# First version of a two-phase raw-semaphore kernel: layernorm with split-precision gated feed-forward and query projection, then 16-token-block attention with output projection

A Trainium2 kernel in raw Bass, reviewed for correctness before it was run.

## The reference

~~~python
import numpy as np
import jax
import jax.numpy as jnp
def _softmax(x, axis=-1):
    return jax.nn.softmax(x, axis=axis)
def _gelu(x):
    return jax.nn.gelu(x, approximate=True)
def _silu(x):
    return jax.nn.silu(x)
def _sigmoid(x):
    return jax.nn.sigmoid(x)
def _layernorm(x, axis=-1, eps=1e-05):
    m = jnp.mean(x, axis=axis, keepdims=True)
    v = jnp.var(x, axis=axis, keepdims=True)
    return (x - m) / jnp.sqrt(v + eps)
def _scatter_add(tgt, idx, src, axis=0):
    return tgt.at[idx].add(src)
def _segment_sum(src, seg, n):
    return jax.ops.segment_sum(src, seg, n)
kernel_name = 'mk_prb_d1_jaxref_r8_ec6bf3'
def setup_inputs(seed: int=0):
    np.random.seed(seed)
    _w = jnp.asarray
    def _L0_attn_setup():
        import jax, jax.numpy as jnp
        import numpy as np
        import math
        EMB = 128
        HEADS = 16
        B, S = (2, 256)
        key = jax.random.key(seed)
        k_x, k_wq, k_bq, k_wu, k_bu = jax.random.split(key, 5)
        lim = 1.0 / math.sqrt(EMB)
        x = jax.random.normal(k_x, (B, S, EMB), dtype=jnp.float32)
        wq = jax.random.uniform(k_wq, (EMB, EMB), jnp.float32, -lim, lim)
        bq = jax.random.uniform(k_bq, (EMB,), jnp.float32, -lim, lim)
        wu = jax.random.uniform(k_wu, (EMB, EMB), jnp.float32, -lim, lim)
        bu = jax.random.uniform(k_bu, (EMB,), jnp.float32, -lim, lim)
        return {'x': x, 'wq': wq, 'bq': bq, 'wu': wu, 'bu': bu}
    _L0_attn_in = _L0_attn_setup()
    def _L0_ffn_setup():
        import jax, jax.numpy as jnp
        import numpy as np
        D_IN, D_HID = (128, 512)
        def _ternary(key, shape):
            return jax.random.randint(key, shape, -1, 2).astype(jnp.float32)
        def _tlin(x, w, s):
            return jnp.einsum('bsi,oi->bso', x, w) * s
        key = jax.random.key(seed)
        ks = jax.random.split(key, 12)
        inv = lambda fan: 1.0 / np.sqrt(fan).astype(np.float32)
        return {'x': jax.random.normal(ks[0], (4, 256, D_IN), dtype=jnp.float32), 'w1_w': _ternary(ks[1], (D_HID, D_IN)), 'w1_s': jax.random.uniform(ks[2], (D_HID,), dtype=jnp.float32) * inv(D_IN), 'w2_w': _ternary(ks[3], (D_HID, D_IN)), 'w2_s': jax.random.uniform(ks[4], (D_HID,), dtype=jnp.float32) * inv(D_IN), 'h1_w': _ternary(ks[5], (D_HID, D_HID)), 'h1_s': jax.random.uniform(ks[6], (D_HID,), dtype=jnp.float32) * inv(D_HID), 'h2_w': _ternary(ks[7], (D_HID, D_HID)), 'h2_s': jax.random.uniform(ks[8], (D_HID,), dtype=jnp.float32) * inv(D_HID), 'w3_w': _ternary(ks[9], (D_IN, D_HID)), 'w3_s': jax.random.uniform(ks[10], (D_IN,), dtype=jnp.float32) * inv(D_HID)}
    _L0_ffn_in = _L0_ffn_setup()
    _d = {'L0_attn_x': _L0_attn_in['x'], 'L0_attn_wq': _L0_attn_in['wq'], 'L0_attn_bq': _L0_attn_in['bq'], 'L0_attn_wu': _L0_attn_in['wu'], 'L0_attn_bu': _L0_attn_in['bu'], 'L0_ffn_w1_w': _L0_ffn_in['w1_w'], 'L0_ffn_w1_s': _L0_ffn_in['w1_s'], 'L0_ffn_w2_w': _L0_ffn_in['w2_w'], 'L0_ffn_w2_s': _L0_ffn_in['w2_s'], 'L0_ffn_h1_w': _L0_ffn_in['h1_w'], 'L0_ffn_h1_s': _L0_ffn_in['h1_s'], 'L0_ffn_h2_w': _L0_ffn_in['h2_w'], 'L0_ffn_h2_s': _L0_ffn_in['h2_s'], 'L0_ffn_w3_w': _L0_ffn_in['w3_w'], 'L0_ffn_w3_s': _L0_ffn_in['w3_s']}
    _x0 = _d['L0_attn_x']
    _d['L0_attn_x'] = jax.random.normal(jax.random.fold_in(jax.random.key(seed), 1), (32, 256, 128), dtype=_x0.dtype)
    del _x0
    return _d
def reference(L0_attn_x, L0_attn_wq, L0_attn_bq, L0_attn_wu, L0_attn_bu, L0_ffn_w1_w, L0_ffn_w1_s, L0_ffn_w2_w, L0_ffn_w2_s, L0_ffn_h1_w, L0_ffn_h1_s, L0_ffn_h2_w, L0_ffn_h2_s, L0_ffn_w3_w, L0_ffn_w3_s):
    def _L0_attn_ref(x, wq, bq, wu, bu):
        import jax, jax.numpy as jnp
        import numpy as np
        import math
        EMB = 128
        HEADS = 16
        B, S = (2, 256)
        b, s, emb = x.shape
        hd = emb // HEADS
        q = jnp.einsum('bse,oe->bso', x, wq) + bq
        qh = q.reshape(HEADS, b, s, hd)
        kh = qh
        vh = qh
        scale = 1.0 / math.sqrt(emb)
        scores = jnp.einsum('hbqd,hbkd->hbqk', qh, kh) * scale
        attn = jax.nn.softmax(scores, axis=-1)
        out = jnp.einsum('hbqk,hbkd->hbqd', attn, vh)
        out = out.reshape(b, s, emb)
        return jnp.einsum('bse,oe->bso', out, wu) + bu
    def _L0_ffn_ref(x, w1_w, w1_s, w2_w, w2_s, h1_w, h1_s, h2_w, h2_s, w3_w, w3_s):
        import jax, jax.numpy as jnp
        import numpy as np
        D_IN, D_HID = (128, 512)
        def _ternary(key, shape):
            return jax.random.randint(key, shape, -1, 2).astype(jnp.float32)
        def _tlin(x, w, s):
            return jnp.einsum('bsi,oi->bso', x, w) * s
        h = jax.nn.silu(_tlin(x, w1_w, w1_s)) * _tlin(x, w2_w, w2_s)
        h = jax.nn.gelu(_tlin(h, h1_w, h1_s), approximate=False)
        h = jax.nn.gelu(_tlin(h, h2_w, h2_s), approximate=False)
        return _tlin(h, w3_w, w3_s)
    x = L0_attn_x
    xn = _layernorm(x, axis=-1)
    x = x + _L0_attn_ref(xn, L0_attn_wq, L0_attn_bq, L0_attn_wu, L0_attn_bu) + _L0_ffn_ref(xn, L0_ffn_w1_w, L0_ffn_w1_s, L0_ffn_w2_w, L0_ffn_w2_s, L0_ffn_h1_w, L0_ffn_h1_s, L0_ffn_h2_w, L0_ffn_h2_s, L0_ffn_w3_w, L0_ffn_w3_s)
    return x
_drawn_inputs = setup_inputs
def setup_inputs(seed=0):
    import zlib
    import numpy as np
    out = dict(_drawn_inputs(seed))
    spreads = {}
    factors = {}
    for name, (base, spread) in spreads.items():
        noise = np.random.default_rng([zlib.crc32(name.encode()), seed]).standard_normal(out[name].shape)
        drawn = base * np.exp(spread * noise) if base else spread * noise
        out[name] = jnp.asarray(drawn.astype(out[name].dtype))
    for name, factor in factors.items():
        out[name] = (out[name] * factor).astype(out[name].dtype)
    return out
~~~

## The kernel

A first version; none has passed the check yet.

The first block normalises tokens, transposes them and runs the ternary feed-forward as fp32r high and low products, using the weights' low parts only if a flag finds them non-zero. It also writes the query projection to DRAM as three bf16 parts. The second block treats each run of 16 tokens as one 256-position head, computes transposed scores from six part products, and takes row maxima through the symmetry of scores whose keys equal the queries. It feeds the negated maxima back as three extra contraction rows, then exponentiates, multiplies by values with a ones column, normalises, projects and adds into `y_sum`. Five engines run as a software pipeline over hand-counted semaphores, with initial credits standing for free buffers.

~~~python
from contextlib import ExitStack
import numpy as np
import concourse.bass as bass
from concourse import mybir
from concourse.alu_op_type import AluOpType as ALU
F32 = mybir.dt.float32
F32R = mybir.dt.float32r
BF16 = mybir.dt.bfloat16
I32 = mybir.dt.int32
ACT = mybir.ActivationFunctionType
AX = mybir.AxisListType
BATCH, SEQ, EMB, HID = 32, 256, 128, 512
TOKENS = BATCH * SEQ
P = 128
HEADS = 16
HD = EMB // HEADS
NJ = EMB // HD
HEAD_TOK = SEQ // NJ
POS = SEQ
EPS = 1e-5
SCORE_SCALE = 1.0 / float(np.sqrt(EMB))
TT = 512
SUB = TT // P
KB = HID // P
PAIRS = TOKENS // (2 * TT)
HF_RING = 4
OPS = 3 * 2 * KB
FF_SLOTS = 3
W1, W2, H1, H2 = 0, HID, 2 * HID, (2 + KB) * HID
W3 = H2 + KB * HID
WQ = W3 + KB * P
WCOLS = WQ + P
AT = 256
NB = AT // HEAD_TOK
A_TILES = TOKENS // AT
COLG = 4
GROUPS = NB // COLG
NBUF = 4
CHUNKS = POS // P
ROWS = 6 * HD
PARTS_OF_KEYS, PARTS_OF_QUERIES = (0, 0, 0, 1, 1, 2), (0, 1, 2, 0, 1, 0)
PV_ROWS = 32
LOADS = ((0, 0, 1), (1, 0, 1), (2, 0, 2), (4, 1, 2)), ((0, 0, 3), (3, 0, 2), (5, 0, 1))
KEYS_LOADED, QUERIES_LOADED = 16 * len(LOADS[0]), 16 * len(LOADS[1])
def block_of(k):
    return COLG * (k % COLG) + k // COLG
def wait_alone(engine, semaphore, value, passed):
    engine.wait_ge(semaphore, value)
    engine.sem_inc(passed, 1)
def feed_forward(nc, io, mem, sem):
    ps_ff, ps_prep = mem["ps_ff"], mem["ps_prep"]
    w_hi, w_lo, h_hi, h_lo = mem["w_hi"], mem["w_lo"], mem["h_hi"], mem["h_lo"]
    hf, silu_out, y_sum = mem["hf"], mem["silu_out"], mem["y_sum"]
    x_nat, xn_nat, xn_hi, xn_lo = mem["x_nat"], mem["xn_nat"], mem["xn_hi"], mem["xn_lo"]
    q_full, q_rest, q_part = mem["q_full"], mem["q_rest"], mem["q_part"]
    stats, moments, var_eps, rstd = mem["stats"], mem["moments"], mem["var_eps"], mem["rstd"]
    scales, bias_q = mem["scales"], mem["bias_q"]
    FREE = 2
    def slot_is_free(pe, p, j):
        before, pair = (j - FF_SLOTS, p) if j >= FF_SLOTS else (j - FF_SLOTS + 18, p - 1)
        if before < 8:
            pe.wait_ge(sem["gated"], FREE + 8 * pair + before + 1)
        elif before < 16:
            pe.wait_ge(sem["gelu_full"], 16 + 16 * pair + 2 * (before - 8) + 2)
        else:
            pe.wait_ge(sem["ff_added"], FREE + 2 * pair + before - 16 + 1)
    def h_ready(pe, p, k):
        pe.wait_ge(sem["h_hi_done"], HF_RING + OPS * p + k)
        pe.wait_ge(sem["h_lo_done"], HF_RING + OPS * p + k)
    with nc.Block() as block:
        @block.sync
        def _(sp):
            def load_x(u, pair, first):
                if not first:
                    wait_alone(sp, sem["sub_normed"], 2 * SUB * pair, sem["sp_passed"])
                src = io["x"].rearrange("(n s p) e -> p n s e", p=P, s=SUB)
                if first:
                    src = src[:, u]
                else:
                    src = src[:, bass.ds(2 * pair + u, 1)].rearrange("p o s e -> p (o s) e")
                sp.dma_start(x_nat[:, u], src).then_inc(sem[f"x_loaded{u}"], 16)
            for u in range(2):
                load_x(u, 0, True)
            staged = y_sum[:, TOKENS - WCOLS:]
            for n, (name, at, blocks, cols) in enumerate((("w1", W1, 1, HID), ("w2", W2, 1, HID), ("h1", H1, KB, HID),
                                                          ("h2", H2, KB, HID), ("w3", W3, KB, P), ("wq", WQ, 1, P))):
                to = staged[:, at:at + blocks * cols].rearrange("p (b c) -> p b c", c=cols)
                sp.dma_start(to, io[name].rearrange("(b p) c -> p b c", p=P)).then_inc(sem["w_loaded"], 16)
            wait_alone(sp, sem["w_split"], 2, sem["sp_passed"])
            half = TOKENS // 2
            sp.dma_start(y_sum[:, half:], io["xT"][:, half:]).then_inc(sem["xT_loaded"], 16)
            def store_q(u, pair):
                wait_alone(sp, sem["q_third"], 2 * pair + u + 1, sem["sp_passed"])
                to = io["q_parts"][:, :, bass.ds((2 * pair + u) * TT, TT)].rearrange("c f t -> f c t")
                sp.dma_start(to, q_part[:, u]).then_inc(sem[f"q_stored{u}"], 16)
            for u in range(2):
                store_q(u, 0)
            with sp.Fori(0, PAIRS - 1) as p:
                for u in range(2):
                    load_x(u, p + 1, False)
                for u in range(2):
                    store_q(u, p + 1)
            for u in range(2):
                wait_alone(sp, sem[f"q_stored{u}"], 16 + 16 * PAIRS, sem["sp_passed"])
        @block.gpsimd
        def _(pool):
            pool.dma_start(mem["ident"][:], io["ident"]).then_inc(sem["small_loaded"], 16)
            for n, name in enumerate(("w1s", "w2s", "h1s", "h2s")):
                pool.dma_start(scales[:, n * KB:(n + 1) * KB], io[name]).then_inc(sem["small_loaded"], 16)
            pool.dma_start(scales[:, 4 * KB:4 * KB + 1], io["w3s"]).then_inc(sem["small_loaded"], 16)
            pool.dma_start(bias_q[:], io["bq"]).then_inc(sem["small_loaded"], 16)
            pool.dma_start(y_sum[:, :TOKENS // 4], io["xT"][:, :TOKENS // 4]).then_inc(sem["xT_first"], 16)
            wait_alone(pool, sem["w_split"], 2, sem["pool_passed"])
            pool.dma_start(y_sum[:, TOKENS // 4:TOKENS // 2], io["xT"][:, TOKENS // 4:TOKENS // 2]).then_inc(sem["xT_second"], 16)
            pool.memset(mem["minus_half"][:], -0.5).then_inc(sem["const_set"], 1)
            wait_alone(pool, sem["const_set"], 1, sem["pool_passed"])
            def inverse_deviation(pair):
                wait_alone(pool, sem["var_ready"], pair + 1, sem["pool_passed"])
                nc.gpsimd.tensor_tensor(rstd[:], var_eps[:], mem["minus_half"][:], ALU.pow).then_inc(sem["rstd_ready"], 1)
            def q_remainders(pair):
                for u in range(2):
                    wait_alone(pool, sem["q_first"], 2 * pair + u + 1, sem["pool_passed"])
                    nc.gpsimd.tensor_tensor(q_rest[:, u], q_full[:, u], q_part[:, u, 0], ALU.subtract).then_inc(sem["q_rest_ready"], 1)
                for u in range(2):
                    wait_alone(pool, sem["q_second"], 2 * pair + u + 1, sem["pool_passed"])
                    nc.gpsimd.tensor_tensor(q_part[:, u, 2], q_rest[:, u], q_part[:, u, 1], ALU.subtract).then_inc(sem["q_third"], 1)
            inverse_deviation(0)
            q_remainders(0)
            with pool.Fori(0, PAIRS - 1) as p:
                inverse_deviation(p + 1)
                q_remainders(p + 1)
        @block.vector
        def _(dve):
            staged = y_sum[:, TOKENS - WCOLS:]
            dve.sem_inc(sem["gated"], FREE)
            dve.sem_inc(sem["ff_added"], FREE)
            dve.sem_inc(sem["h_lo_done"], HF_RING)
            dve.memset(mem["ones"][:], 1.0).then_inc(sem["const_set"], 2)
            dve.wait_ge(sem["w_loaded"], 6 * 16)
            dve.wait_ge(sem["w_hi_done"], 1)
            nc.vector.tensor_tensor(w_lo[:], staged, w_hi[:].bitcast(F32), ALU.subtract).then_inc(sem["w_split"], 2)
            dve.wait_ge(sem["w_split"], 2)
            nc.vector.tensor_reduce(out=mem["lo_max"][:], in_=w_lo[:, :WQ].bitcast(F32), axis=AX.X, op=ALU.max,
                                    apply_absolute_value=True).then_inc(sem["lo_max_ready"], 1)
            dve.wait_ge(sem["lo_sum_ready"], 1)
            nc.vector.tensor_scalar(mem["flag"][:], ps_prep[0:1, 0, 0:1], 0.0, None, ALU.not_equal).then_inc(sem["flag_ready"], 1)
            def norm_inputs(pair):
                for u in range(2):
                    dve.wait_ge(sem[f"x_loaded{u}"], 16 * (pair + 1))
                    for s in range(SUB):
                        nc.vector.bn_stats(out=stats[:, u * SUB + s], in_=x_nat[:, u, s]).then_inc(sem["stats_done"], 1)
                for n in range(2 * SUB):
                    if n == 0:
                        wait_alone(dve, sem["stats_done"], 2 * SUB * (pair + 1), sem["dve_passed"])
                    nc.vector.bn_aggr(out=moments[:, n], in_=stats[:, n]).then_inc(sem["moments_done"], 1)
                dve.wait_ge(sem["moments_done"], 2 * SUB * (pair + 1))
                nc.vector.tensor_scalar(var_eps[:], moments[:, :, 1], EPS, None, ALU.add).then_inc(sem["var_ready"], 1)
                dve.wait_ge(sem["rstd_ready"], pair + 1)
                dve.wait_ge(sem["transposed"], 2 + 2 * pair)
                for n in range(2 * SUB):
                    u, s = n // SUB, n % SUB
                    nc.vector.tensor_scalar(xn_nat[:, u, s], x_nat[:, u, s], moments[:, n, 0:1], rstd[:, n:n + 1],
                                            ALU.subtract, ALU.mult).then_inc(sem["sub_normed"], 1)
            def lo_part(p, k, layer, u, b):
                if layer == 0:
                    dve.wait_ge(sem["gated"], FREE + 8 * p + k + 1)
                else:
                    dve.wait_ge(sem["gelu_full"], 16 + 16 * p + (k - 8) + 1)
                dve.wait_ge(sem["h_hi_done"], HF_RING + OPS * p + k + 1)
                nc.vector.tensor_tensor(h_lo[:, layer % 2, u, b], hf[:, k % HF_RING], h_hi[:, layer % 2, u, b].bitcast(F32),
                                        ALU.subtract).then_inc(sem["h_lo_done"], 1)
            def xn_low(pair):
                for u in range(2):
                    dve.wait_ge(sem["xn_hi_done"], 2 * pair + u + 1)
                    nc.vector.tensor_tensor(xn_lo[:, u], ps_prep[:, u], xn_hi[:, u].bitcast(F32), ALU.subtract).then_inc(sem["xn_lo_done"], 1)
            def pair_of_tiles(p, more):
                for u in range(2):
                    for b in range(KB):
                        k, slot = KB * u + b, (KB * u + b) % FF_SLOTS
                        dve.wait_ge(sem["silu_done"], FREE + 8 * p + k + 1)
                        dve.wait_ge(sem["h_hi_done"], OPS * p + k + 1)
                        dve.wait_ge(sem["h_lo_done"], OPS * p + k + 1)
                        nc.vector.scalar_tensor_tensor(out=hf[:, k % HF_RING], in0=ps_ff[:, slot, 1], scalar=scales[:, KB + b:KB + b + 1],
                                                       in1=silu_out[:, k % 2], op0=ALU.mult, op1=ALU.mult).then_inc(sem["gated"], 1)
                        lo_part(p, k, 0, u, b)
                if more:
                    norm_inputs(p + 1)
                for u in range(2):
                    for b in range(KB):
                        lo_part(p, 8 + KB * u + b, 1, u, b)
                if more:
                    xn_low(p + 1)
                for u in range(2):
                    for b in range(KB):
                        lo_part(p, 16 + KB * u + b, 2, u, b)
                if more:
                    q_seconds(p + 1)
                for u in range(2):
                    slot = (16 + u) % FF_SLOTS
                    dve.wait_ge(sem["down_done"], 2 * p + u + 1)
                    to = y_sum[:, bass.ds((2 * p + u) * TT, TT)]
                    nc.vector.scalar_tensor_tensor(out=to, in0=ps_ff[:, slot, 0], scalar=scales[:, 4 * KB:4 * KB + 1], in1=to,
                                                   op0=ALU.mult, op1=ALU.add).then_inc(sem["ff_added"], 1)
            def q_seconds(pair):
                for u in range(2):
                    dve.wait_ge(sem["q_rest_ready"], 2 * pair + u + 1)
                    nc.vector.tensor_copy(q_part[:, u, 1], q_rest[:, u]).then_inc(sem["q_second"], 1)
            norm_inputs(0)
            xn_low(0)
            q_seconds(0)
            dve.wait_ge(sem["small_loaded"], 7 * 16)
            dve.wait_ge(sem["xT_first"], 16)
            dve.wait_ge(sem["xT_second"], 16)
            dve.wait_ge(sem["xT_loaded"], 16)
            with dve.Fori(0, PAIRS - 1) as p:
                pair_of_tiles(p, True)
            pair_of_tiles(PAIRS - 1, False)
        @block.scalar
        def _(act):
            act.sem_inc(sem["gelu_full"], 16)
            act.sem_inc(sem["h_hi_done"], HF_RING)
            act.sem_inc(sem["silu_done"], FREE)
            for u in range(2):
                act.sem_inc(sem[f"q_stored{u}"], 16)
            act.wait_ge(sem["w_loaded"], 6 * 16)
            nc.scalar.activation(w_hi[:], y_sum[:, TOKENS - WCOLS:], ACT.Identity).then_inc(sem["w_hi_done"], 1)
            act.wait_ge(sem["small_loaded"], 7 * 16)
            def xn_high(pair):
                for u in range(2):
                    act.wait_ge(sem["transposed"], 2 + 2 * pair + u + 1)
                    nc.scalar.activation(xn_hi[:, u], ps_prep[:, u], ACT.Identity).then_inc(sem["xn_hi_done"], 1)
            def q_out(pair):
                for u in range(2):
                    act.wait_ge(sem["q_product"], 2 * pair + u + 1)
                    act.wait_ge(sem[f"q_stored{u}"], 16 + 16 * pair)
                    nc.scalar.activation(q_full[:, u], ps_prep[:, u], ACT.Identity, bias=bias_q[:, 0:1])
                    nc.scalar.activation(q_part[:, u, 0], ps_prep[:, u], ACT.Identity, bias=bias_q[:, 0:1]).then_inc(sem["q_first"], 1)
            def silu(p, k):
                act.wait_ge(sem["up_done"], 8 * p + k + 1)
                act.wait_ge(sem["gated"], 8 * p + k + 1)
                nc.scalar.activation(silu_out[:, k % 2], ps_ff[:, k % FF_SLOTS, 0], ACT.Silu, scale=scales[:, k % KB:k % KB + 1]).then_inc(sem["silu_done"], 1)
            def high_copy(p, k):
                act.wait_ge(sem["gated"], FREE + 8 * p + k + 1)
                nc.scalar.activation(h_hi[:, 0, k // KB, k % KB], hf[:, k % HF_RING], ACT.Identity).then_inc(sem["h_hi_done"], 1)
            def gelu(p, layer, u, b):
                k = 8 * layer + KB * u + b
                slot = 8 + (k - 8) // 2
                src = ps_ff[:, slot % FF_SLOTS, b % 2]
                s = scales[:, (1 + layer) * KB + b:(1 + layer) * KB + b + 1]
                act.wait_ge(sem["hidden_done"], 16 * p + (k - 8) + 1)
                nc.scalar.activation(h_hi[:, layer % 2, u, b], src, ACT.Gelu, scale=s).then_inc(sem["h_hi_done"], 1)
                act.wait_ge(sem["h_lo_done"], OPS * p + k + 1)
                act.wait_ge(sem["h_hi_done"], OPS * p + k + 1)
                nc.scalar.activation(hf[:, k % HF_RING], src, ACT.Gelu, scale=s).then_inc(sem["gelu_full"], 1)
            def pair_of_tiles(p, more):
                silu(p, 0)
                for k in range(1, 2 * KB):
                    silu(p, k)
                    high_copy(p, k - 1)
                high_copy(p, 2 * KB - 1)
                for u in range(2):
                    for b in range(KB):
                        gelu(p, 1, u, b)
                if more:
                    xn_high(p + 1)
                for u in range(2):
                    for b in range(KB):
                        gelu(p, 2, u, b)
                    if more and u == 0:
                        q_out(p + 1)
            xn_high(0)
            q_out(0)
            with act.Fori(0, PAIRS - 1) as p:
                pair_of_tiles(p, True)
            pair_of_tiles(PAIRS - 1, False)
        @block.tensor
        def _(pe):
            pe.sem_inc(sem["transposed"], 2)
            pe.wait_ge(sem["lo_max_ready"], 1)
            pe.wait_ge(sem["const_set"], 3)
            nc.tensor.matmul(ps_prep[0:1, 0, 0:1], mem["lo_max"][:], mem["ones"][:], start=True, stop=True).then_inc(sem["lo_sum_ready"], 1)
            pe.wait_ge(sem["small_loaded"], 7 * 16)
            def transposes(pair, first):
                for u in range(2):
                    pe.wait_ge(sem["sub_normed"], 2 * SUB * pair + SUB * (u + 1))
                    if first:
                        pe.wait_ge(sem["flag_ready"], 1)
                    else:
                        pe.wait_ge(sem["q_first"], 2 * pair + u - 1)
                    for s in range(SUB):
                        last = nc.tensor.transpose(ps_prep[:, u, s * P:(s + 1) * P], xn_nat[:, u, s], mem["ident"][:])
                    last.then_inc(sem["transposed"], 1)
            def q_product(pair):
                for u in range(2):
                    pe.wait_ge(sem["xn_hi_done"], 2 * pair + u + 1)
                    pe.wait_ge(sem["xn_lo_done"], 2 * pair + u + 1)
                    terms = [(w, a) for w in (w_hi, w_lo) for a in (xn_hi, xn_lo)]
                    for n, (w, a) in enumerate(terms):
                        last = nc.tensor.matmul(ps_prep[:, u], w[:, WQ:WQ + P], a[:, u], start=(n == 0), stop=(n == len(terms) - 1))
                    last.then_inc(sem["q_product"], 1)
            def up(p, u, parts):
                for b in range(KB):
                    j = KB * u + b
                    slot_is_free(pe, p, j)
                    for half, at in ((0, W1), (1, W2)):
                        terms = [(w, a) for w in parts for a in (xn_hi, xn_lo)]
                        for n, (w, a) in enumerate(terms):
                            last = nc.tensor.matmul(ps_ff[:, j % FF_SLOTS, half], w[:, at + b * P:at + (b + 1) * P], a[:, u],
                                                    start=(n == 0), stop=(n == len(terms) - 1))
                    last.then_inc(sem["up_done"], 1)
            def hidden(p, layer, u, parts):
                at = (None, H1, H2)[layer]
                h_ready(pe, p, 8 * (layer - 1) + KB * (u + 1))
                for b in range(KB):
                    j = 8 + 4 * (layer - 1) + 2 * u + b // 2
                    if b % 2 == 0:
                        slot_is_free(pe, p, j)
                    terms = [(w, h, i) for i in range(KB) for w in parts for h in (h_hi, h_lo)]
                    for n, (w, h, i) in enumerate(terms):
                        c = at + i * HID + b * P
                        last = nc.tensor.matmul(ps_ff[:, j % FF_SLOTS, b % 2], w[:, c:c + P], h[:, (layer - 1) % 2, u, i],
                                                start=(n == 0), stop=(n == len(terms) - 1))
                    last.then_inc(sem["hidden_done"], 1)
            def down(p, u, parts):
                j = 16 + u
                slot_is_free(pe, p, j)
                h_ready(pe, p, 16 + KB * (u + 1))
                terms = [(w, h, i) for i in range(KB) for w in parts for h in (h_hi, h_lo)]
                for n, (w, h, i) in enumerate(terms):
                    c = W3 + i * P
                    last = nc.tensor.matmul(ps_ff[:, j % FF_SLOTS, 0], w[:, c:c + P], h[:, 0, u, i],
                                            start=(n == 0), stop=(n == len(terms) - 1))
                last.then_inc(sem["down_done"], 1)
            def pair_of_tiles(p, more, parts):
                up(p, 0, parts)
                up(p, 1, parts)
                hidden(p, 1, 0, parts)
                hidden(p, 1, 1, parts)
                if more:
                    transposes(p + 1, False)
                hidden(p, 2, 0, parts)
                if more:
                    q_product(p + 1)
                hidden(p, 2, 1, parts)
                down(p, 0, parts)
                down(p, 1, parts)
            def all_pairs(parts):
                with pe.Fori(0, PAIRS - 1) as p:
                    pair_of_tiles(p, True, parts)
                pair_of_tiles(PAIRS - 1, False, parts)
            transposes(0, True)
            q_product(0)
            general = pe.value_load(mem["flag"][0:1, 0:1])
            with pe.If(general != 0):
                all_pairs((w_hi, w_lo))
            with pe.Else():
                all_pairs((w_hi,))
FF_SEMS = ("sp_passed pool_passed dve_passed w_loaded w_hi_done w_split lo_max_ready lo_sum_ready flag_ready const_set small_loaded xT_first xT_second "
           "xT_loaded x_loaded0 x_loaded1 stats_done moments_done var_ready rstd_ready sub_normed transposed "
           "xn_hi_done xn_lo_done q_product q_first q_rest_ready q_second q_third q_stored0 q_stored1 up_done silu_done "
           "gated hidden_done gelu_full h_hi_done h_lo_done down_done ff_added").split()
MAX_FREE = EXP_FREE = PV_FREE = PROJ_FREE = Y_FREE = 2
SHIFT_DMAS = 16 * 3 * CHUNKS
STAGE_DMAS = 16 * COLG
READ_DMAS = 16 * (1 + HD)
class Tile:
    def __init__(self, lap, at):
        self.lap, self.at = lap, at
    def __add__(self, n):
        return Tile(self.lap, self.at + n)
    def number(self):
        return self.lap * NBUF + self.at
    def laps(self, ring):
        return self.lap * (NBUF // ring) + self.at // ring
    def exists(self):
        return not isinstance(self.lap, int) or 0 <= self.number() < A_TILES
    def past(self, n):
        return not isinstance(self.lap, int) or self.number() >= n
def steps(engine, step):
    loops = (A_TILES - 5) // NBUF
    for t in range(-2, 2):
        step(Tile(0, t))
    with engine.Fori(0, loops) as lap:
        for at in range(2, 2 + NBUF):
            step(Tile(lap, at))
    for t in range(2 + NBUF * loops, A_TILES + 2):
        step(Tile(0, t))
def attention(nc, io, mem, sem):
    qk, qq, v_aug, probs = mem["qk"], mem["qq"], mem["v_aug"], mem["probs"]
    ps_max, ps_exp, ps_pv, ps_misc = mem["ps_max"], mem["ps_exp"], mem["ps_pv"], mem["ps_misc"]
    row_max, neg_max, shift_rest, shift_part = mem["row_max"], mem["neg_max"], mem["shift_rest"], mem["shift_part"]
    o_stage, o_feat, o_sum, y_sum = mem["o_stage"], mem["o_feat"], mem["o_sum"], mem["y_sum"]
    JC = NJ // CHUNKS
    with nc.Block() as block:
        @block.sync
        def _(sp):
            sp.dma_start(mem["pick"][:], io["pick"]).then_inc(sem["b_small"], 16)
            sp.dma_start(mem["wu"][:], io["wu"]).then_inc(sem["b_small"], 16)
            sp.dma_start(mem["bias_u"][:], io["bu"]).then_inc(sem["b_small"], 16)
            def load(n):
                for to, loads, loaded in ((mem["k_raw"][:, n.at % 2], LOADS[0], sem[f"k_loaded{n.at % 2}"]),
                                          (qq[:, n.at % NBUF], LOADS[1], sem[f"q_loaded{n.at % NBUF}"])):
                    for row, part, many in loads:
                        src = io["q_parts"][part:part + many].rearrange("c (d j) t -> (c d) j t", j=NJ)
                        sp.dma_start(to[row * HD:(row + many) * HD], src[:, :, bass.ds(n.number() * AT, AT)]).then_inc(loaded, 16)
            def step(t):
                n = t + 3
                if n.exists():
                    if t.past(1):
                        wait_alone(sp, sem["exp_mm"], NB * t.number(), sem["sp_passed"])
                    if n.past(2):
                        wait_alone(sp, sem["keys_ready"], COLG * (t.number() + 2), sem["sp_passed"])
                    load(n)
                n = t + -2
                if n.exists():
                    wait_alone(sp, sem["y_done"], Y_FREE + n.number() + 1, sem["sp_passed"])
                    cols = bass.ds(n.number() * AT, AT)
                    sp.dma_start(io["out"][:, cols], y_sum[:, cols]).then_inc(sem["y_stored"], 16)
            load(Tile(0, 0))
            steps(sp, step)
            wait_alone(sp, sem["y_stored"], 16 * A_TILES, sem["sp_passed"])
        @block.gpsimd
        def _(pool):
            pool.memset(qk[32:64].rearrange("p n b c -> p (n b c)"), 1.0).then_inc(sem["ones_set"], 1)
            wait_alone(pool, sem["ones_set"], 1, sem["pool_passed"])
            pool.memset(v_aug[:].rearrange("p n c v -> p (n c v)"), 0.0).then_inc(sem["v_set"], 1)
            wait_alone(pool, sem["v_set"], 1, sem["pool_passed"])
            pool.memset(v_aug[:, :, :, HD], 1.0).then_inc(sem["v_set"], 1)
            def shift_rows(n):
                b, done = n.at % 2, 3 * n.number()
                wait_alone(pool, sem["shift_first"], n.number() + 1, sem["pool_passed"])
                nc.gpsimd.tensor_tensor(shift_rest[:], neg_max[:], shift_part[:, b, 0], ALU.subtract).then_inc(sem["shift_work"], 1)
                wait_alone(pool, sem["shift_work"], done + 1, sem["pool_passed"])
                nc.gpsimd.tensor_copy(shift_part[:, b, 1], shift_rest[:]).then_inc(sem["shift_work"], 1)
                wait_alone(pool, sem["shift_work"], done + 2, sem["pool_passed"])
                nc.gpsimd.tensor_tensor(shift_part[:, b, 2], shift_rest[:], shift_part[:, b, 1], ALU.subtract).then_inc(sem["shift_work"], 1)
                wait_alone(pool, sem["shift_work"], done + 3, sem["pool_passed"])
                cols = bass.ds(n.number() * AT, AT)
                for c in range(CHUNKS):
                    for part in range(3):
                        to = io["shift_rows"][part, c * JC:(c + 1) * JC, cols].rearrange("j (b t) -> b j t", t=HEAD_TOK)
                        pool.dma_start(to, shift_part[c * NB:(c + 1) * NB, b, part].rearrange("b (j t) -> b j t", t=HEAD_TOK)
                                       ).then_inc(sem["shift_stored"], 16)
                wait_alone(pool, sem["shift_stored"], SHIFT_DMAS * (n.number() + 1), sem["pool_passed"])
                pool.dma_start(qq[ROWS:ROWS + 3, n.at % NBUF], io["shift_rows"][:, :, cols]).then_inc(sem[f"shift_set{b}"], 16)
            def to_features(n):
                b = n.at % 2
                wait_alone(pool, sem["pv_out"], PV_FREE + GROUPS * (n.number() + 1), sem["pool_passed"])
                for c in range(COLG):
                    to = io["o_rows"][:, :, bass.ds(n.number() * AT + c * GROUPS * HEAD_TOK, GROUPS * HEAD_TOK)]
                    src = o_stage[PV_ROWS * c:PV_ROWS * c + HD + 1, b].rearrange("p j s t -> p j (s t)")
                    pool.dma_start(to, src).then_inc(sem[f"o_written{b}"], 16)
                wait_alone(pool, sem[f"o_written{b}"], STAGE_DMAS * (n.laps(2) + 1), sem["pool_passed"])
                wait_alone(pool, sem["projected"], PROJ_FREE + n.number() - 1, sem["pool_passed"])
                cols = bass.ds(n.number() * AT, AT)
                pool.dma_start(o_feat[:, b], io["o_rows"][0:HD, :, cols].rearrange("d j t -> (d j) t")).then_inc(sem[f"o_read{b}"], 16)
                for d in range(HD):
                    pool.dma_start(o_sum[d * NJ:(d + 1) * NJ, b], io["o_rows"][HD, :, cols]).then_inc(sem[f"o_read{b}"], 16)
            def step(t):
                if (t + 1).exists():
                    shift_rows(t + 1)
                if (t + -1).exists():
                    to_features(t + -1)
            steps(pool, step)
        @block.vector
        def _(dve):
            dve.sem_inc(sem["max_done"], MAX_FREE)
            dve.sem_inc(sem["y_done"], Y_FREE)
            dve.wait_ge(sem["b_small"], 3 * 16)
            dve.wait_ge(sem["ones_set"], 1)
            def keys_in_order(n, part):
                if part == 0:
                    dve.wait_ge(sem[f"k_loaded{n.at % 2}"], KEYS_LOADED * (n.laps(2) + 1))
                    if n.past(4):
                        dve.wait_ge(sem["exp_mm"], NB * (n.number() - 3))
                bs = slice(part * NB // 4, (part + 1) * NB // 4)
                src = mem["k_raw"][:, n.at % 2].rearrange("p j (b t) -> p b j t", t=HEAD_TOK)[:, bs]
                nc.vector.tensor_copy(qk[0:ROWS, n.at % NBUF, bs].rearrange("p b (j t) -> p b j t", t=HEAD_TOK), src).then_inc(sem["keys_ready"], 1)
            for part in range(4):
                keys_in_order(Tile(0, 0), part)
            def step(t):
                n, old = t + 2, t + -2
                b = old.at % 2
                for k in range(NB):
                    if n.exists():
                        at = block_of(k)
                        dve.wait_ge(sem["max_mm"], NB * n.number() + k + 1)
                        nc.vector.tensor_reduce(out=row_max[:, n.at % 2, :, at], in_=ps_max[:, k % 2].rearrange("p (c q) -> p c q", q=POS),
                                                axis=AX.X, op=ALU.max).then_inc(sem["max_done"], 1)
                    if k >= 9 and k % 2 and (t + 3).exists():
                        keys_in_order(t + 3, (k - 9) // 2)
                    if old.exists() and k == 3:
                        dve.wait_ge(sem[f"o_read{b}"], READ_DMAS * (old.laps(2) + 1))
                        nc.vector.reciprocal(o_sum[:, b], o_sum[:, b]).then_inc(sem["sum_inverted"], 1)
                    if old.exists() and k == 5:
                        dve.wait_ge(sem["sum_inverted"], old.number() + 1)
                        nc.vector.tensor_tensor(o_feat[:, b], o_feat[:, b], o_sum[:, b], ALU.mult).then_inc(sem["o_normed"], 1)
                    if old.exists() and k == 11:
                        dve.wait_ge(sem["projected"], PROJ_FREE + old.number() + 1)
                        to = y_sum[:, bass.ds(old.number() * AT, AT)]
                        nc.vector.scalar_tensor_tensor(out=to, in0=ps_misc[:, (t.at + 1) % 2, 0:AT], scalar=mem["bias_u"][:, 0:1], in1=to,
                                                       op0=ALU.add, op1=ALU.add).then_inc(sem["y_done"], 1)
            steps(dve, step)
        @block.scalar
        def _(act):
            act.sem_inc(sem["exp_done"], EXP_FREE)
            act.sem_inc(sem["pv_out"], PV_FREE)
            act.wait_ge(sem["v_set"], 2)
            def values_out(n):
                act.wait_ge(sem["max_mm"], NB * (n.number() + 1))
                src = ps_misc[:, n.at % 2, 0:NB * CHUNKS * HD].rearrange("p (c v) -> p c v", v=HD)
                nc.scalar.activation(v_aug[:, n.at % NBUF, :, 0:HD], src, ACT.Copy).then_inc(sem["v_done"], 1)
            def shift_out(n):
                b = n.at % 2
                act.wait_ge(sem["max_turned"], n.number() + 1)
                if n.past(1):
                    act.wait_ge(sem["shift_work"], 3 * n.number())
                if n.past(2):
                    act.wait_ge(sem["shift_stored"], SHIFT_DMAS * (n.number() - 1))
                src = ps_misc[0:CHUNKS * NB, (n.at + 0) % 2, 0:P]
                nc.scalar.activation(neg_max[:], src, ACT.Copy, scale=-1.0)
                nc.scalar.activation(shift_part[:, b, 0], src, ACT.Copy, scale=-1.0).then_inc(sem["shift_first"], 1)
            def pv_out(n, s):
                done = GROUPS * n.number() + s
                act.wait_ge(sem["pv_mm"], PV_FREE + done + 1)
                if s == 0 and n.past(2):
                    act.wait_ge(sem[f"o_written{n.at % 2}"], STAGE_DMAS * n.laps(2))
                nc.scalar.activation(o_stage[:, n.at % 2, :, s], ps_pv[:, s % 2, 0:POS].rearrange("p (j t) -> p j t", t=HEAD_TOK),
                                     ACT.Copy).then_inc(sem["pv_out"], 1)
            def step(t):
                for k in range(NB):
                    s = k // COLG
                    if t.exists():
                        act.wait_ge(sem["exp_mm"], NB * t.number() + k + 1)
                        if k % COLG == 0:
                            act.wait_ge(sem["pv_mm"], PV_FREE + GROUPS * t.number() + s - 1)
                        nc.scalar.activation(probs[:, k % (2 * COLG)], ps_exp[:, k % 2], ACT.Exp, scale=SCORE_SCALE).then_inc(sem["exp_done"], 1)
                    if k == 0 and (t + 1).exists():
                        values_out(t + 1)
                    if k == 5 and (t + 1).exists():
                        shift_out(t + 1)
                    if k % COLG == COLG - 1:
                        n = t if s else t + -1
                        if n.exists():
                            pv_out(n, (s - 1) % GROUPS)
            steps(act, step)
        @block.tensor
        def _(pe):
            pe.sem_inc(sem["pv_mm"], PV_FREE)
            pe.sem_inc(sem["projected"], PROJ_FREE)
            pe.wait_ge(sem["b_small"], 3 * 16)
            pe.wait_ge(sem["ones_set"], 1)
            def keys(n, k, c, rows):
                return qk[0:rows, n.at % NBUF, block_of(k), c * P:(c + 1) * P]
            def queries(n, k, rows):
                at = block_of(k) * HEAD_TOK
                return qq[0:rows, n.at % NBUF, :, at:at + HEAD_TOK]
            def scores(n, k, rows, bank, values=None):
                for c in range(CHUNKS):
                    if values is not None:
                        col = (CHUNKS * k + c) * HD
                        nc.tensor.matmul(values[:, col:col + HD], keys(n, k, c, ROWS), mem["pick"][:], start=True, stop=True)
                    last = nc.tensor.matmul(bank[:, c * POS:(c + 1) * POS], keys(n, k, c, rows), queries(n, k, rows), start=True, stop=True)
                return last
            def weighted_values(n, s, c):
                done = GROUPS * n.number() + s
                if c == 0:
                    pe.wait_ge(sem["exp_done"], EXP_FREE + COLG * (done + 1))
                    pe.wait_ge(sem["pv_out"], PV_FREE + done - 1)
                    if s == 0:
                        pe.wait_ge(sem["v_done"], n.number() + 1)
                for g in range(COLG):
                    k = COLG * s + g
                    last = nc.tensor.matmul(ps_pv[PV_ROWS * g:PV_ROWS * (g + 1), s % 2, 0:POS], v_aug[:, n.at % NBUF, CHUNKS * k + c],
                                            probs[:, k % (2 * COLG), c * POS:(c + 1) * POS], start=(c == 0), stop=(c == CHUNKS - 1))
                if c == CHUNKS - 1:
                    last.then_inc(sem["pv_mm"], 1)
            def step(t):
                n, old = t + 2, t + -2
                for k in range(NB):
                    s = k // COLG
                    if n.exists():
                        if k == 0:
                            pe.wait_ge(sem["keys_ready"], COLG * (n.number() + 1))
                            pe.wait_ge(sem[f"q_loaded{n.at % NBUF}"], QUERIES_LOADED * (n.laps(NBUF) + 1))
                            if t.past(0):
                                pe.wait_ge(sem["shift_first"], t.number() + 1)
                            if t.past(3):
                                pe.wait_ge(sem["y_done"], Y_FREE + t.number() - 2)
                        pe.wait_ge(sem["max_done"], MAX_FREE + NB * n.number() + k - 1)
                        scores(n, k, ROWS, ps_max[:, k % 2], ps_misc[:, n.at % 2]).then_inc(sem["max_mm"], 1)
                    if k == 4 and (t + 1).exists():
                        pe.wait_ge(sem["max_done"], MAX_FREE + NB * (t.number() + 2))
                        pe.wait_ge(sem["v_done"], t.number() + 2)
                        nc.tensor.transpose(ps_misc[0:CHUNKS * NB, (t.at + 1) % 2, 0:P],
                                            row_max[:, (t.at + 1) % 2].rearrange("p c b -> p (c b)"), mem["ident"][:]).then_inc(sem["max_turned"], 1)
                    if t.exists():
                        if k == 0:
                            pe.wait_ge(sem[f"shift_set{t.at % 2}"], 16 * (t.laps(2) + 1))
                        pe.wait_ge(sem["exp_done"], EXP_FREE + NB * t.number() + k - 1)
                        scores(t, k, ROWS + 3, ps_exp[:, k % 2]).then_inc(sem["exp_mm"], 1)
                    if k == 9 and old.exists():
                        pe.wait_ge(sem["o_normed"], old.number() + 1)
                        if (t + 1).exists():
                            pe.wait_ge(sem["shift_first"], t.number() + 2)
                        nc.tensor.matmul(ps_misc[:, (t.at + 1) % 2, 0:AT], mem["wu"][:], o_feat[:, old.at % 2], start=True, stop=True
                                         ).then_inc(sem["projected"], 1)
                    if k % 2 == 1:
                        m = t if s else t + -1
                        if m.exists():
                            weighted_values(m, (s - 1) % GROUPS, (k % COLG) // 2)
            steps(pe, step)
B_SEMS = ("b_small ones_set v_set k_loaded0 k_loaded1 keys_ready q_loaded0 q_loaded1 q_loaded2 q_loaded3 max_mm max_done max_turned shift_first shift_work "
          "shift_stored shift_set0 shift_set1 exp_mm exp_done pv_mm pv_out v_done o_written0 o_written1 o_read0 o_read1 sum_inverted "
          "o_normed projected y_done y_stored").split()
INPUTS = ("x xT w1 w2 h1 h2 w3 wq wu w1s w2s h1s h2s w3s bq bu ident pick").split()
def build(nc, arrays):
    io = {n: nc.dram_tensor(f"in_{n}", arrays[f"in_{n}"].shape, mybir.dt.from_np(arrays[f"in_{n}"].dtype), kind="ExternalInput").ap()
          for n in INPUTS}
    io["out"] = nc.dram_tensor("out_T", (EMB, TOKENS), F32, kind="ExternalOutput").ap()
    io["q_parts"] = nc.dram_tensor("q_parts", (3, EMB, TOKENS), BF16, kind="Internal").ap()
    io["o_rows"] = nc.dram_tensor("o_rows", (HD + 1, NJ, TOKENS), F32, kind="Internal").ap()
    io["shift_rows"] = nc.dram_tensor("shift_rows", (3, NJ, TOKENS), BF16, kind="Internal").ap()
    with ExitStack() as both:
        def sbuf(stack, name, shape, dtype=F32):
            mem[name] = stack.enter_context(nc.sbuf_tensor(name, shape, dtype))
        def psum(stack, name, shape):
            mem[name] = stack.enter_context(nc.psum_tensor(name, shape, F32))
        mem = {}
        sbuf(both, "y_sum", [P, TOKENS])
        sbuf(both, "ident", [P, P])
        sem = {n: both.enter_context(nc.semaphore(n)) for n in FF_SEMS + B_SEMS}
        with ExitStack() as a:
            for name, shape, dtype in (
                    ("w_hi", [P, WCOLS], F32R), ("w_lo", [P, WCOLS], F32R), ("h_hi", [P, 2, 2, KB, TT], F32R), ("h_lo", [P, 2, 2, KB, TT], F32R),
                    ("hf", [P, HF_RING, TT], F32), ("silu_out", [P, 2, TT], F32), ("x_nat", [P, 2, SUB, P], F32), ("xn_nat", [P, 2, SUB, P], F32),
                    ("xn_hi", [P, 2, TT], F32R), ("xn_lo", [P, 2, TT], F32R), ("q_full", [P, 2, TT], F32), ("q_rest", [P, 2, TT], F32),
                    ("q_part", [P, 2, 3, TT], BF16), ("stats", [P, 2 * SUB, 6], F32), ("moments", [P, 2 * SUB, 2], F32),
                    ("var_eps", [P, 2 * SUB], F32), ("rstd", [P, 2 * SUB], F32), ("minus_half", [P, 2 * SUB], F32),
                    ("scales", [P, 4 * KB + 1], F32), ("bias_q", [P, 1], F32), ("ones", [P, 1], F32), ("lo_max", [P, 1], F32), ("flag", [1, 1], I32)):
                sbuf(a, name, shape, dtype)
            psum(a, "ps_ff", [P, FF_SLOTS, 2, TT])
            psum(a, "ps_prep", [P, 2, TT])
            feed_forward(nc, io, mem, sem)
        with ExitStack() as b:
            for name, shape, dtype in (
                    ("qk", [64, NBUF, NB, POS], BF16), ("k_raw", [ROWS, 2, NJ, AT], BF16), ("qq", [64, NBUF, NJ, AT], BF16), ("v_aug", [P, NBUF, NB * CHUNKS, PV_ROWS], F32),
                    ("probs", [P, 2 * COLG, CHUNKS * POS], F32), ("row_max", [P, 2, CHUNKS, NB], F32), ("neg_max", [CHUNKS * NB, P], F32),
                    ("shift_rest", [CHUNKS * NB, P], F32), ("shift_part", [CHUNKS * NB, 2, 3, P], BF16), ("o_stage", [P, 2, NJ, GROUPS, HEAD_TOK], F32),
                    ("o_feat", [P, 2, AT], F32), ("o_sum", [P, 2, AT], F32), ("wu", [P, P], F32), ("bias_u", [P, 1], F32), ("pick", [ROWS, HD], BF16)):
                sbuf(b, name, shape, dtype)
            psum(b, "ps_max", [P, 2, 512])
            psum(b, "ps_exp", [P, 2, 512])
            psum(b, "ps_pv", [P, 2, 512])
            psum(b, "ps_misc", [P, 2, 512])
            attention(nc, io, mem, sem)
def kernel(L0_attn_x, L0_attn_wq, L0_attn_bq, L0_attn_wu, L0_attn_bu, L0_ffn_w1_w, L0_ffn_w1_s, L0_ffn_w2_w, L0_ffn_w2_s,
           L0_ffn_h1_w, L0_ffn_h1_s, L0_ffn_h2_w, L0_ffn_h2_s, L0_ffn_w3_w, L0_ffn_w3_s):
    import concourse.bacc as bacc
    import ml_dtypes
    from concourse.bass_utils import run_bass_kernel_spmd
    def laid(a):
        return np.ascontiguousarray(np.asarray(a))
    x = laid(L0_attn_x).reshape(TOKENS, EMB)
    order = np.arange(EMB).reshape(NJ, HD).T.ravel()
    pick = np.zeros((ROWS, HD), ml_dtypes.bfloat16)
    for block, part in enumerate(PARTS_OF_KEYS):
        if part not in PARTS_OF_KEYS[:block]:
            pick[block * HD + np.arange(HD), np.arange(HD)] = 1
    columns = lambda s: laid(np.asarray(s).reshape(-1, P).T)
    arrays = {
        "in_x": x, "in_xT": laid(x.T),
        "in_w1": laid(np.asarray(L0_ffn_w1_w).T), "in_w2": laid(np.asarray(L0_ffn_w2_w).T),
        "in_h1": laid(np.asarray(L0_ffn_h1_w).T), "in_h2": laid(np.asarray(L0_ffn_h2_w).T), "in_w3": laid(np.asarray(L0_ffn_w3_w).T),
        "in_wq": laid(np.asarray(L0_attn_wq)[order].T), "in_wu": laid(np.asarray(L0_attn_wu).T[order]),
        "in_w1s": columns(L0_ffn_w1_s), "in_w2s": columns(L0_ffn_w2_s), "in_h1s": columns(L0_ffn_h1_s), "in_h2s": columns(L0_ffn_h2_s),
        "in_w3s": columns(L0_ffn_w3_s), "in_bq": columns(np.asarray(L0_attn_bq)[order]), "in_bu": columns(L0_attn_bu),
        "in_ident": np.eye(P, dtype=np.float32), "in_pick": pick,
    }
    nc = bacc.Bacc("TRN2", target_bir_lowering=False, num_devices=1)
    build(nc, arrays)
    result = run_bass_kernel_spmd(nc, [arrays], core_ids=[0])
    return laid(result.results[0]["out_T"].T).reshape(BATCH, SEQ, EMB)
~~~

## The check

The check is the build for the chip, then a run in the instruction-level simulator with its race detector on. The run must end, and the outputs must be finite and agree with the reference within bounds. The ways it can end:

A. it passes
B. a data race: two accesses to the same memory (SBUF, PSUM or DRAM) that nothing orders, a PSUM bank conflict among them
C. a semaphore race: a wait that different increments can meet, or an increment or clear that is not ordered with a wait and can change what the wait sees
D. deadlock or hang: instructions wait on each other for ever, whether the build finds the cycle, the simulator stops, or the run times out
E. NaN or inf turns up in an output or on the way
F. wrong values: finite, but they differ from the reference by more than the check allows
G. a read of memory that was never written or still holds another tile's data, or an access out of bounds
H. the build refuses the kernel: no space, an operand or instruction that the hardware rules do not allow, or a check of the builder such as low-precision accumulation
I. the chip stops the program with an error

## The review, before the run

**Space.** Phase one uses about 189 KB per partition and phase two about 165 KB, `y_sum` included. Each phase fills exactly 8 PSUM banks. There are 72 semaphores.

**Feed-forward PSUM slots.** Eighteen uses per pair over 3 slots keep the same mapping from pair to pair.
- `slot_is_free` at p=0 asks for `gelu_full` 16 and `ff_added` 1 and 2. The credits are 16 and 2.
- A gelu slot is released only by the second read, because `gelu_full` follows `h_hi_done`.

**`hf` ring.** `h_hi_done >= OPS*p+k+1` with a credit of 4 means op k-4 is finished. OPS=24 is a multiple of 4, so the rule holds across pairs.

**`h_hi`, `h_lo`.** Layer 2 reuses index 0 only after `hidden_done` of layer 2. On PE that follows every layer-1 read.

**`ps_prep`.** Transposes of the next pair wait for `q_first` at 2*pair+u-1, which is the previous `q_out`. `xn_low` waits for `xn_hi_done`, so its read of that bank comes after ACT's `xn_high` read.

**Order of pairs.** PE, ACT, DVE, Pool and SP were followed through one pair. `norm_inputs(p+1)` needs transposes of pair p, and `q_out(p+1)` needs stores of pair p. No cycle appears.

**Staging in `y_sum`.** Weights start at column 2432 and the early xT quarter ends at 2048. The other xT loads wait for `w_split`, which follows both readers.

**Attention layout.** The reshape makes (head, batch) a run of 16 tokens with position 16·t+j. The code uses j-major order for keys, values, queries and shifts alike. Part rows (0,0,0,1,1,2) against (0,1,2,0,1,0) match `LOADS`. `block_of(4s+g)=4g+s` matches the 64-token writes from `o_stage`.

**`ps_misc`.** In step t, bank t%2 takes values of t+2. Bank (t+1)%2 takes the max transpose, then the projection.
- The transpose waits for `v_done >= t+2`, and the projection waits for `shift_first >= t+2`.
- The next values wait for `shift_first` and `y_done >= 2+t-2`, evaluated in the following step.
- In the tail, where no values are written, `o_normed` follows the older `y_done` on DVE.

**`ps_pv`.** Four start matmuls hit four different quadrants, then four accumulate. The Trainium skill (PSUM — Partial Sum Buffer) limits a start's clearing to bank × quadrant, so the groups do not erase each other.

**Rings.**
- `qk` and `qq` wait for `exp_mm` of tile n-4.
- `probs` waits for `pv_mm` of two groups earlier.
- `o_stage` waits for `o_written` of n-2.
- `o_feat` and `o_sum` wait for `projected` of n-2.
- `k_raw` waits for `keys_ready` of n-2.

**Loop edges.** Six laps cover t=2..25, and static steps cover -2..1 and 26..33. `past()` is true for symbolic tiles, but `y_done >= 2` at t=2 is already met by the credit.

**DMA counts.** 64, 48, 96, 64 and 144 per tile match the waits. Each semaphore's batch is consumed before the next batch is issued.

**Least trusted: `const_set`.** DVE adds 2 and Pool adds 1, while Pool waits for 1 to cover its own `minus_half` memset. By then `w_split` has passed, so the count is already 2 and that wait orders nothing.

The `pow` is still ordered another way. PE waits for `const_set` 3, then comes `lo_sum_ready`, then DVE's flag, then `var_ready`, then Pool. The two increments are themselves ordered through `w_split`. A strict semaphore check might still object.

**Second doubt: `q_stored`.** ACT credits it with 16 before any DMA uses it. The Trainium skill (DMA: Bandwidth & Descriptors) asks for a dedicated semaphore that is zero at first DMA use. The counts are consistent and ordered, so this is a matter of what the tools enforce.

**Builder doubts.** The moving operand is [51,16,16] against an output of [128,256], PE runs `value_load` and `If`, and Pool runs `pow`. The two phases also rely on the block boundary being a barrier, since attention buffers reuse phase-one memory.

**Uninitialised reads.** All 48 key rows are loaded. Rows 48–50 of `qk` are ones, and `v_aug` is cleared before values arrive.

**Numerics.** High/low fp32r products and three-part bf16 scores should sit close to fp32. The symmetric maximum differs from the true one only by rounding.

Chances: A 0.62, B 0.10, C 0.09, D 0.03, E 0.02, F 0.04, G 0.02, H 0.07, I 0.01.

Forecast: A.

## The result

The version passed the check.

## Why

No earlier try and no run with a part left out is shown, so the explanation rests on counting the code. The slips named below are not run.

**PSUM slots of the feed-forward.** A pair makes 18 uses of 3 slots, so slot numbers repeat exactly from pair to pair. A hidden-layer slot holds two banks. It is released by `pe.wait_ge(sem["gelu_full"], 16 + 16 * pair + 2 * (before - 8) + 2)`, after both halves are read. With `+ 1` instead, use 11 could write the second half of slot 2 while ACT still reads it for use 8. The `h_ready` wait of `hidden(p, 1, 1, ...)` only covers layer 0 and would not stop it.

**The `hf` ring.** Gelu operation 12 writes the same entry as operation 8. `act.wait_ge(sem["h_lo_done"], OPS * p + k + 1)` then asks for 24p + 13. With the credit of 4, that means nine finished subtractions of the pair, operation 8 included. One less would let ACT overwrite what DVE is still subtracting from.

**The `qq` ring.** SP loads tile t+3 into the entry of tile t-1. `wait_alone(sp, sem["exp_mm"], NB * t.number(), ...)` says all 16 score products of tile t-1 are done. SP's previous `y_done` wait follows a projection issued at k = 9 and DVE's add at k = 11, so it would not cover the tile's last products.

**DRAM round trips.** Each tile's shifts go out in 6 DMAs, which is the 96 of `SHIFT_DMAS`. Pool waits for the full total before reading `shift_rows` back. `o_rows` has the same shape, with 4 DMAs and 64. A smaller total could let the read start before all rows had landed.

**Weights staged in `y_sum`.** Staging starts at column 8192 - 5760 = 2432, and the early load ends at 2048. The later loads wait for `w_split`. DVE's subtraction raises it, after itself waiting for ACT's `w_hi_done`.

**`const_set`.** Pool's wait for 1 is already met by DVE's increment of 2, so it does not order `minus_half`. PE's wait for 3 does, through `lo_sum_ready`, the flag operation and `var_ready`, all before Pool's `pow`.

**Layout and numerics.** A head is 16 tokens by 16 groups of 8 features, in j-major order for keys, queries and shifts. The part pairs (0,0), (0,1), (0,2), (1,0), (1,1), (2,0) form a symmetric set. A maximum over queries therefore equals the one over keys up to rounding, and `Exp` sees arguments near or below zero.

Many other waits have a second cover in steady state. One is the projection's `shift_first`: by k = 9 PE has waited for exponentials that ACT issues after `shift_out`.

**Not settled.** The feed-forward weights are -1, 0 and 1, which a rounded high part should hold exactly. The flag should then be zero, and `all_pairs((w_hi, w_lo))` would not be run. The pass also does not show which of the doubled waits could be removed.

## On a chip

The pass leaves open whether results on a chip stay within the bounds. The Trainium skill (ScalarE: Activation LUTs) describes these functions as piecewise cubic tables, with `exp` measured up to 165 ULP off, and nothing shown says how closely the simulator follows the tables for `Silu`, `Gelu` and `Exp`. Behaviour of the fp32r products and of Pool's `pow` on a chip rests on nothing shown.

## The review in hindsight

The forecast was right. What supported it was counting the feed-forward slots and the `hf` ring with their credits included, across the wrap from one pair to the next, and following `const_set` past the wait that orders nothing to the chain ending in `var_ready`. The `q_stored` credit and the builder doubts were left open, and the pass answers them for this check, not for a chip.

Two things were thin. The list under "Rings" gives each wait equal weight, though several are doubled by queue order, while SP's `exp_mm` wait for `qq` stands alone; that one deserved the numbers. The review also does not say that ternary weights should leave the low-part branch unused, so a pass says little about that branch's values.

## What to carry to other kernels

In a hand-synchronised pipeline, write each reuse wait as "which operation has finished", credit subtracted, and check it at the first trip, at the loop wrap and in the tail. Then find the waits with no second cover from queue order, because an off-by-one there has nothing to hide it. When two engines raise one semaphore, check whether a low wait is already met by the other's increment and, if so, find the chain that really orders the data. Where a run-time flag picks between code paths, a pass vouches for values only on the path the inputs take.
